# Combine phase: the second expert's weighted rows are summed on the tensor engine together with the shared expert's output, with the matching semaphore counts and scalar-engine order

A Trainium2 kernel in raw Bass, reviewed for correctness before it was run.

## The reference

~~~python
import numpy as np
import jax
import jax.numpy as jnp
def _softmax(x, axis=-1):
    return jax.nn.softmax(x, axis=axis)
def _gelu(x):
    return jax.nn.gelu(x, approximate=True)
def _silu(x):
    return jax.nn.silu(x)
def _sigmoid(x):
    return jax.nn.sigmoid(x)
def _layernorm(x, axis=-1, eps=1e-05):
    m = jnp.mean(x, axis=axis, keepdims=True)
    v = jnp.var(x, axis=axis, keepdims=True)
    return (x - m) / jnp.sqrt(v + eps)
def _scatter_add(tgt, idx, src, axis=0):
    return tgt.at[idx].add(src)
def _segment_sum(src, seg, n):
    return jax.ops.segment_sum(src, seg, n)
kernel_name = 'mk_flamingo_gated_d1_seqx_r8_338a50'
def setup_inputs(seed: int=0):
    np.random.seed(seed)
    _w = jnp.asarray
    def _rec_inputs():
        import jax
        import jax.numpy as jnp
        _rk = jax.random.key(seed)
        x = 7.22e-05 + 1 * jax.random.normal(jax.random.fold_in(_rk, 1), (128, 64, 128), jnp.float32)
        _lenS = 64 - jax.random.randint(jax.random.fold_in(_rk, 7), (128,), 0, max(1, 64 // 4) + 1, jnp.int32)
        _lenS2 = 64 - jax.random.randint(jax.random.fold_in(_rk, 8), (128,), 0, max(1, 64 // 4) + 1, jnp.int32)
        _ctx_1024P = jax.random.normal(jax.random.fold_in(_rk, 11), (128, 16, 128), jnp.float32)
        _ctx_1024c = jax.random.dirichlet(jax.random.fold_in(_rk, 511), 0.3 * jnp.ones((16,), jnp.float32), (128, 64))
        _ctx_1024t = jnp.einsum('bsk,bkd->bsd', _ctx_1024c, _ctx_1024P)
        _ctx_1024t = _ctx_1024t * jax.lax.rsqrt(jnp.mean(jnp.square(_ctx_1024t)) + 1e-12) * 0.953939
        ctx_1024 = 4.13588e-05 + 0.999923 * (_ctx_1024t + 0.3 * jax.random.normal(jax.random.fold_in(_rk, 611), (128, 64, 128), jnp.float32))
        _validS = jnp.arange(64)[None, :] < _lenS[:, None]
        _validS2 = jnp.arange(64)[None, :] < _lenS2[:, None]
        _causal = jnp.tril(jnp.ones((64, 64), dtype=bool))
        mask_1x1xSxS2_ff0 = jnp.where(jnp.ones((1, 1, 64, 64), dtype=bool), 0.0, -1000000000.0).astype(jnp.float32)
        mask_BxS2_ik0 = jnp.where(jnp.broadcast_to(_validS2[:, :], (128, 64)), 0, 1).astype(jnp.int32)
        _g = jax.random.normal(jax.random.fold_in(_rk, 9001), (2, 1), jnp.float32)
        _g = jnp.sign(_g) * jnp.maximum(jnp.abs(_g), 1.0) + (_g == 0) * 1.0
        g_xattn = _g[0]
        g_ffn = _g[1]
        return (x, ctx_1024, mask_1x1xSxS2_ff0, mask_BxS2_ik0, g_xattn, g_ffn)
    x, ctx_1024, mask_1x1xSxS2_ff0, mask_BxS2_ik0, g_xattn, g_ffn = _rec_inputs()
    def _L0_xattn_setup():
        import jax, jax.numpy as jnp
        import numpy as np
        H = 16
        D_MODEL = 128
        D_K = D_MODEL // H
        B, S = (4, 256)
        def _split_heads(x):
            b, s, _ = x.shape
            return x.reshape(b, s, H, D_K).transpose(0, 2, 1, 3)
        key = jax.random.key(seed)
        ks = jax.random.split(key, 12)
        scale = 1.0 / np.sqrt(D_MODEL)
        inp = {'query': jax.random.normal(ks[0], (B, S, D_MODEL), jnp.float32), 'key_in': jax.random.normal(ks[1], (B, S, D_MODEL), jnp.float32), 'value': jax.random.normal(ks[2], (B, S, D_MODEL), jnp.float32), 'src_mask': jnp.zeros((1, 1, S, S), jnp.float32), 'pad_mask': jax.random.randint(ks[3], (B, S), 0, 2, jnp.int32), 'Wq': jax.random.normal(ks[4], (D_MODEL, D_MODEL), jnp.float32) * scale, 'bq': jnp.zeros((D_MODEL,), jnp.float32), 'Wk': jax.random.normal(ks[5], (D_MODEL, D_MODEL), jnp.float32) * scale, 'bk': jnp.zeros((D_MODEL,), jnp.float32), 'Wv': jax.random.normal(ks[6], (D_MODEL, D_MODEL), jnp.float32) * scale, 'bv': jnp.zeros((D_MODEL,), jnp.float32), 'Wo': jax.random.normal(ks[7], (D_MODEL, D_MODEL), jnp.float32) * scale, 'bo': jnp.zeros((D_MODEL,), jnp.float32)}
        return inp
    _L0_xattn_all = _L0_xattn_setup()
    _L0_xattn_in = {k: v for k, v in _L0_xattn_all.items() if k in ('Wq', 'bq', 'Wk', 'bk', 'Wv', 'bv', 'Wo', 'bo')}
    del _L0_xattn_all
    def _L0_ffn_setup():
        import jax, jax.numpy as jnp
        import numpy as np
        E = 8
        K = 2
        LN_EPS = 1e-05
        def _expert_ffn(x, w1, b1, gate, w2, b2):
            h = jax.nn.gelu((x @ w1 + b1) * gate, approximate=False)
            return h @ w2 + b2
        key = jax.random.key(seed)
        B, S, D, F = (4, 256, 128, 512)
        F2 = F // 2
        ks = jax.random.split(key, 8)
        s = 0.02
        return {'hidden_states': jax.random.normal(ks[0], (B, S, D), jnp.float32), 'router_w': jax.random.normal(ks[1], (D, E), jnp.float32) * s, 'router_b': jnp.zeros((E,), jnp.float32), 'w1': jax.random.normal(ks[2], (E, D, F), jnp.float32) * s, 'b1': jnp.zeros((E, F), jnp.float32), 'gate': jnp.ones((E, F), jnp.float32), 'w2': jax.random.normal(ks[3], (E, F, D), jnp.float32) * s, 'b2': jnp.zeros((E, D), jnp.float32), 'sw1': jax.random.normal(ks[4], (D, F2), jnp.float32) * s, 'sb1': jnp.zeros((F2,), jnp.float32), 'sgate': jnp.ones((F2,), jnp.float32), 'sw2': jax.random.normal(ks[5], (F2, D), jnp.float32) * s, 'sb2': jnp.zeros((D,), jnp.float32), 'shared_weight': jnp.float32(0.5), 'ln_g': jnp.ones((D,), jnp.float32), 'ln_b': jnp.zeros((D,), jnp.float32)}
    _L0_ffn_all = _L0_ffn_setup()
    _L0_ffn_in = {k: v for k, v in _L0_ffn_all.items() if k in ('router_w', 'router_b', 'w1', 'b1', 'gate', 'w2', 'b2', 'sw1', 'sb1', 'sgate', 'sw2', 'sb2', 'shared_weight', 'ln_g', 'ln_b')}
    del _L0_ffn_all
    return {'x': x, 'ctx_1024': ctx_1024, 'mask_1x1xSxS2_ff0': mask_1x1xSxS2_ff0, 'mask_BxS2_ik0': mask_BxS2_ik0, 'g_xattn': g_xattn, 'g_ffn': g_ffn, 'L0_xattn_Wq': _L0_xattn_in['Wq'], 'L0_xattn_bq': _L0_xattn_in['bq'], 'L0_xattn_Wk': _L0_xattn_in['Wk'], 'L0_xattn_bk': _L0_xattn_in['bk'], 'L0_xattn_Wv': _L0_xattn_in['Wv'], 'L0_xattn_bv': _L0_xattn_in['bv'], 'L0_xattn_Wo': _L0_xattn_in['Wo'], 'L0_xattn_bo': _L0_xattn_in['bo'], 'L0_ffn_router_w': _L0_ffn_in['router_w'], 'L0_ffn_router_b': _L0_ffn_in['router_b'], 'L0_ffn_w1': _L0_ffn_in['w1'], 'L0_ffn_b1': _L0_ffn_in['b1'], 'L0_ffn_gate': _L0_ffn_in['gate'], 'L0_ffn_w2': _L0_ffn_in['w2'], 'L0_ffn_b2': _L0_ffn_in['b2'], 'L0_ffn_sw1': _L0_ffn_in['sw1'], 'L0_ffn_sb1': _L0_ffn_in['sb1'], 'L0_ffn_sgate': _L0_ffn_in['sgate'], 'L0_ffn_sw2': _L0_ffn_in['sw2'], 'L0_ffn_sb2': _L0_ffn_in['sb2'], 'L0_ffn_shared_weight': _L0_ffn_in['shared_weight'], 'L0_ffn_ln_g': _L0_ffn_in['ln_g'], 'L0_ffn_ln_b': _L0_ffn_in['ln_b']}
def reference(x, ctx_1024, mask_1x1xSxS2_ff0, mask_BxS2_ik0, g_xattn, g_ffn, L0_xattn_Wq, L0_xattn_bq, L0_xattn_Wk, L0_xattn_bk, L0_xattn_Wv, L0_xattn_bv, L0_xattn_Wo, L0_xattn_bo, L0_ffn_router_w, L0_ffn_router_b, L0_ffn_w1, L0_ffn_b1, L0_ffn_gate, L0_ffn_w2, L0_ffn_b2, L0_ffn_sw1, L0_ffn_sb1, L0_ffn_sgate, L0_ffn_sw2, L0_ffn_sb2, L0_ffn_shared_weight, L0_ffn_ln_g, L0_ffn_ln_b):
    import jax
    import jax.numpy as jnp
    def _L0_xattn_ref(query, key_in, value, src_mask, pad_mask, Wq, bq, Wk, bk, Wv, bv, Wo, bo):
        import jax, jax.numpy as jnp
        import numpy as np
        H = 16
        D_MODEL = 128
        D_K = D_MODEL // H
        B, S = (4, 256)
        def _split_heads(x):
            b, s, _ = x.shape
            return x.reshape(b, s, H, D_K).transpose(0, 2, 1, 3)
        q = _split_heads(query @ Wq.T + bq)
        k = _split_heads(key_in @ Wk.T + bk)
        v = _split_heads(value @ Wv.T + bv)
        scores = jnp.einsum('bhqd,bhkd->bhqk', q, k) / jnp.sqrt(jnp.float32(D_K))
        pm = pad_mask[:, None, None, :]
        scores = jnp.where(pm == 0, jnp.float32(-1000000000.0), scores)
        scores = scores + src_mask
        p_attn = jax.nn.softmax(scores, axis=-1)
        x = jnp.einsum('bhqk,bhkd->bhqd', p_attn, v)
        x = x.transpose(0, 2, 1, 3).reshape(query.shape[0], -1, H * D_K)
        return x @ Wo.T + bo
    def _L0_ffn_ref(hidden_states, router_w, router_b, w1, b1, gate, w2, b2, sw1, sb1, sgate, sw2, sb2, shared_weight, ln_g, ln_b):
        import jax, jax.numpy as jnp
        import numpy as np
        E = 8
        K = 2
        LN_EPS = 1e-05
        def _expert_ffn(x, w1, b1, gate, w2, b2):
            h = jax.nn.gelu((x @ w1 + b1) * gate, approximate=False)
            return h @ w2 + b2
        x = hidden_states
        logits = jnp.einsum('bsd,de->bse', x, router_w) + router_b
        probs = jax.nn.softmax(logits, axis=-1)
        topk_p, topk_i = jax.lax.top_k(probs, K)
        topk_p = topk_p / jnp.sum(topk_p, axis=-1, keepdims=True)
        combine = jnp.sum(jax.nn.one_hot(topk_i, E, dtype=x.dtype) * topk_p[..., None], axis=-2)
        moe = jnp.zeros_like(x)
        for e in range(E):
            moe = moe + combine[..., e:e + 1] * _expert_ffn(x, w1[e], b1[e], gate[e], w2[e], b2[e])
        shared = _expert_ffn(x, sw1, sb1, sgate, sw2, sb2) * jax.nn.sigmoid(shared_weight)
        y = moe + shared
        mu = jnp.mean(y, axis=-1, keepdims=True)
        var = jnp.var(y, axis=-1, keepdims=True)
        return (y - mu) * jax.lax.rsqrt(var + LN_EPS) * ln_g + ln_b
    x = x + jnp.tanh(g_xattn[0]) * _L0_xattn_ref(_layernorm(x, axis=-1), ctx_1024, ctx_1024, mask_1x1xSxS2_ff0, mask_BxS2_ik0, L0_xattn_Wq, L0_xattn_bq, L0_xattn_Wk, L0_xattn_bk, L0_xattn_Wv, L0_xattn_bv, L0_xattn_Wo, L0_xattn_bo)
    x = x + jnp.tanh(g_ffn[0]) * _L0_ffn_ref(_layernorm(x, axis=-1), L0_ffn_router_w, L0_ffn_router_b, L0_ffn_w1, L0_ffn_b1, L0_ffn_gate, L0_ffn_w2, L0_ffn_b2, L0_ffn_sw1, L0_ffn_sb1, L0_ffn_sgate, L0_ffn_sw2, L0_ffn_sb2, L0_ffn_shared_weight, L0_ffn_ln_g, L0_ffn_ln_b)
    return x
_drawn_inputs = setup_inputs
def setup_inputs(seed=0):
    import zlib
    import numpy as np
    out = dict(_drawn_inputs(seed))
    spreads = {'L0_xattn_bq': (0.0, 0.1),
     'L0_xattn_bk': (0.0, 0.1),
     'L0_xattn_bv': (0.0, 0.1),
     'L0_xattn_bo': (0.0, 0.1),
     'L0_ffn_router_b': (0.0, 0.1),
     'L0_ffn_b1': (0.0, 0.1),
     'L0_ffn_gate': (1.0, 0.2),
     'L0_ffn_b2': (0.0, 0.1),
     'L0_ffn_sb1': (0.0, 0.1),
     'L0_ffn_sgate': (1.0, 0.2),
     'L0_ffn_sb2': (0.0, 0.1),
     'L0_ffn_ln_g': (1.0, 0.2),
     'L0_ffn_ln_b': (0.0, 0.1)}
    factors = {}
    for name, (base, spread) in spreads.items():
        noise = np.random.default_rng([zlib.crc32(name.encode()), seed]).standard_normal(out[name].shape)
        drawn = base * np.exp(spread * noise) if base else spread * noise
        out[name] = jnp.asarray(drawn.astype(out[name].dtype))
    for name, factor in factors.items():
        out[name] = (out[name] * factor).astype(out[name].dtype)
    return out
~~~

## The kernel before

This version passed the check below.

Parts that the change does not touch are left out, as marked.

~~~python
from contextlib import ExitStack
import numpy as np
import concourse.bass as bass
from concourse import mybir
from concourse.alu_op_type import AluOpType as ALU
ACT = mybir.ActivationFunctionType
F32 = mybir.dt.float32
BF16 = mybir.dt.bfloat16
I32 = mybir.dt.int32
F32R = mybir.dt.float32r
X = mybir.AxisListType.X
P = 128
D = 128
H = 16
DK = D // H
HG = 32 // DK
NG = H // HG
S = 64
E = 8
F = 512
FS = 256
QT = 4
QW = QT * D
VS = 48
ROW = D + 2
SL = 256
NEG = -1.0e9
EPS = 1e-5
RSQRT_MAGIC = float(0x5F3759DF)
LN_STEPS = 14
RA_STEPS = 12
RB_STEPS = 5
C_ID = 0
C_TRI = C_ID + P
C_JM = C_TRI + P
C_REV = C_JM + HG
C_BASE = C_REV + QT * E
C_PART = C_BASE + E
C_EXP = C_PART + 1
C_TOKEN = C_EXP + E
# ... lines 41 to 45 left out
def product(pe, out, a, b):
    (ah, al), (bh, bl) = a, b
    pe.matmul(out, ah, bh, start=True, stop=False)
    pe.matmul(out, ah, bl, start=False, stop=False)
    return pe.matmul(out, al, bh, start=False, stop=True)
def steps_listed(NT):
    return 2 * NT * P // SL + E + 3
def constants(NT):
    c = np.zeros((P, C_TOKEN + NT + steps_listed(NT)), np.float32)
    p = np.arange(P)
    c[:, C_ID:C_ID + P] = np.eye(P)
    c[:, C_TRI:C_TRI + P] = p[:, None] < p[None, :]
    c[:, C_JM:C_JM + HG] = (p[:, None] % 32) // DK == np.arange(HG)[None, :]
    c[:, C_REV:C_REV + QT * E] = np.tile(E - np.arange(E), QT)
# ... lines 60 to 65 left out
def bass_kernel(nc, a, out):
    NT = a["x"].shape[0] // 2
    TOK = NT * P
    REGION = TOK + SL
    assert NT % (2 * QT) == 0
    lists = nc.dram_tensor("expert_lists", [E * REGION + 3 * SL, ROW], F32).ap()
    results = nc.dram_tensor("expert_results", [2 * TOK + (E + 1) * SL, D], F32).ap()
# ... lines 73 to 80 left out
def tools(nc, ctx):
    def sb(name, shape, dt=F32):
        return ctx.enter_context(nc.sbuf_tensor(name, shape, dt))
    def sem(name):
        return ctx.enter_context(nc.semaphore(name))
# ... lines 86 to 88 left out
def shared_memory(nc, ctx, NT):
# ... lines 90 to 93 left out
    m.weight = sb("weight", [P, NT, 2])
    m.cst = sb("cst", [P, C_TOKEN + NT + steps_listed(NT)])
    m.gates = sb("gates", [P, 4])
    m.count = sb("count", [P, E])
# ... lines 98 to 100 left out
    m.sw1 = sb("sw1", [P, FS])
    m.sw2 = sb("sw2", [P, FS // P, D])
    m.scols = sb("scols", [P, 3, FS // P])
    m.sb2_row = sb("sb2_row", [P, D])
    m.ln_row = sb("ln_row", [P, 2, D])
    m.shared_in = sem("shared_in")
    m.banks = [ctx.enter_context(nc.psum_tensor(f"bank{i}", [P, 512], F32)) for i in range(8)]
# ... lines 108 to 113 left out
def attention(nc, a, NT, lists, m):
    NQ = NT // QT
    x_all, xn2T, weight, cst, gates, count = m.x_all, m.xn2T, m.weight, m.cst, m.gates, m.count
    xn2, slots, scattered, banks = m.xn2, m.slots, m.scattered, m.banks
    x_rows = a["x"].rearrange("b s d -> (b s) d")
    c_rows = a["ctx_1024"].rearrange("b s d -> (b s) d")
    pad_mask = a["mask_BxS2_ik0"]
    with ExitStack() as ctx:
        sb, sem = tools(nc, ctx)
        ident = cst[:, C_ID:C_ID + P]
        rev = cst[:, C_REV:C_REV + QT * E].rearrange("p (t e) -> p t e", t=QT)
        tri_bf = sb("tri_bf", [P, P], BF16)
        ones_bf = sb("ones_bf", [P, P], BF16)
# ... lines 127 to 149 left out
        PT = sb("PT", [P, 2, 8 * P])
# ... lines 151 to 164 left out
        LT = sb("LT", [P, P])
# ... lines 166 to 199 left out
        passed = sem("a_passed")
        def need(eng, s, item, per=1, k=None, total=NT, apart=False):
            k = per if k is None else k
            if isinstance(item, int):
# ... lines 204 to 211 left out
        def exists(item, total):
            return not isinstance(item, int) or 0 <= item < total
        def loop(eng, step, first, last):
            lo, hi = 2, NQ // 2 - 2
            for j in range(first, min(lo, last)):
                step(j)
            if hi > lo:
                with eng.Fori(lo, hi) as j:
                    step(j)
            for j in range(max(hi, lo), last):
                step(j)
        J0, J1 = -1, NQ // 2 + 2
# ... lines 224 to 227 left out
        def _(sp):
            sp.dma_start(cst[:, :], a["consts"]).then_inc(const_in, 16)
            for t, n in ((w_att, "w_att"), (srcm, "src_mask"), (router, "router"), (cols[:, 0:3], "b_att")):
                sp.dma_start(t if n == "b_att" else t[:], a[n]).then_inc(const_in, 16)
# ... lines 232 to 256 left out
            for i, n in enumerate(("sgate", "sb1")):
                sp.dma_start(m.scols[:, i, :], a[n]).then_inc(m.shared_in, 16)
            sp.dma_start(m.sw2[:, :, :], a["sw2"].rearrange("(c f) d -> f c d", f=P)).then_inc(m.shared_in, 16)
            sp.dma_start(m.sb2_row[:, :], a["sb2"].unsqueeze(0).broadcast_to([P, D])).then_inc(m.shared_in, 16)
            for i, n in enumerate(("ln_g", "ln_b")):
                sp.dma_start(m.ln_row[:, i, :], a[n].unsqueeze(0).broadcast_to([P, D])).then_inc(m.shared_in, 16)
        LOADS = 5
        CONSTS = 16 * 7
        def quad_loaded(eng, j, par, dq, apart=False):
            p2, j2 = (par + dq) % 2, j + (par + dq) // 2
            need(eng, quad_in[p2], j2, per=16 * LOADS, total=NQ // 2, apart=apart)
            return p2
        @block.tensor
        def _(pe):
            pe.wait_ge(const_in, CONSTS)
            pe.wait_ge(setup_dve, 4)
            pe.matmul(att_ps[:, 0:D], bv_mat[:, :], wo, start=True, stop=True).then_inc(setup_pe, 1)
            pe.wait_ge(setup_dve, 5)
            pe.wait_ge(setup_pool, 6)
            def scores(n, u, par, q, h):
# ... lines 277 to 280 left out
                for g in (2 * h, 2 * h + 1):
                    for b in range(2):
                        i = pe.matmul(sc_ps[h][b * S:(b + 1) * S, (g % 2) * 256:(g % 2) * 256 + 256],
                                      qg[:, par, g, u * P + b * S:u * P + (b + 1) * S],
                                      kbd[:, par, 2 * u + b].rearrange("p j k -> p (j k)"), start=True, stop=True)
                i.then_inc(scores_done, 1)
            def turn(n, u):
# ... lines 288 to 294 left out
            def project_out(n, u):
                need(pe, aT_ready, n)
                need(pe, x2_ready, n - 1)
                pe.matmul(out_ps[:, 0:D], aT[:, u % 2, :], wo, start=True, stop=True).then_inc(wo_done, 1)
            def step(j):
                for v in range(2 * QT):
# ... lines 301 to 315 left out
                    if u == 1 and exists(q + 1, NQ):
                        need(pe, xT_ready, q + 1, total=NQ)
                        pe.matmul(fa_ps[:, :], wq, xT[:, :], start=True, stop=True).then_inc(q_done, 1)
                    if u == 2 and exists(q - 2, NQ):
                        need(pe, xn2_ready, q - 2, per=QT, total=NQ)
# ... lines 321 to 324 left out
                    if u == 3 and exists(q + 1, NQ):
# ... lines 326 to 328 left out
                        for t in range(QT):
                            i = pe.matmul(fa_ps[:, t * P:(t + 1) * P], cT[:, t * P:(t + 1) * P], wv,
                                          start=True, stop=True)
                        i.then_inc(v_done, 1)
                    if exists(n - 2, NT):
                        turn(n - 2, (u - 2) % QT)
                    if u == 0 and exists(q - 3, NQ):
# ... lines 336 to 338 left out
                        pe.matmul(pre, tri_bf[:, :], oh_bf[:, :, :].rearrange("p t e -> p (t e)"),
                                  start=True, stop=False, skip_group_check=True)
                        for t in range(QT):
                            for t2 in range(t + 1, QT + 1):
                                i = pe.matmul(out_ps[:, P + t2 * E:P + (t2 + 1) * E], ones_bf[:, :],
                                              oh_bf[:, t, :], start=False, stop=(t == QT - 1),
                                              skip_group_check=True)
                        i.then_inc(pref_done, 1)
                    if exists(n - 4, NT):
# ... lines 348 to 356 left out
                    if u == 1 and exists(q + 1, NQ):
                        need(pe, cT_ready, q + 1, total=NQ)
                        pe.matmul(fb_ps[:, :], wk, cT[:, :], start=True, stop=True).then_inc(k_done, 1)
                    if exists(n - 3, NT):
                        if u == 3:
                            need(pe, v_ready, q, per=4, total=NQ)
                        values(n - 3, (u - 3) % QT, par if u == 3 else 1 - par)
                    if u == 2 and exists(q - 2, NQ):
                        need(pe, x2T_ready, q - 2, total=NQ)
                        need(pe, kT_ready, q + 1, total=NQ)
                        for t in range(QT):
                            i = pe.matmul(fb_ps[32 * t:32 * t + 32, 0:P], rw,
                                          x2T[:, par, t * P:(t + 1) * P], start=True, stop=True)
                        i.then_inc(lg_done, 1)
            def values(n, u, par):
                need(pe, PT_ready, n, per=2)
                need(pe, aT_ready, n - 1)
                for c in range(2):
                    for g in range(NG):
                        p = 2 * g + c
                        pe.matmul(att_ps[32 * g:32 * g + 32, P:2 * P], head_ones[:, 16 - 16 * c:48 - 16 * c],
                                  PT[:, u % 2, p * P:(p + 1) * P], start=(c == 0), stop=(c == 1),
                                  skip_group_check=True)
                for b in range(2):
                    for c in range(2):
                        for g in range(NG):
                            p = 2 * g + c
                            i = pe.matmul(att_ps[32 * g:32 * g + 32, b * S:(b + 1) * S],
                                          vb[:, par, u, b, 16 + VS * p - 16 * c:16 + VS * p - 16 * c + 32],
                                          PT[:, u % 2, p * P + b * S:p * P + (b + 1) * S],
                                          start=(c == 0), stop=(c == 1), skip_group_check=True)
                i.then_inc(att_done, 1)
            loop(pe, step, J0, J1)
        @block.vector
        def _(ve):
            ve.wait_ge(const_in, CONSTS)
            ve.tensor_copy(tri_bf[:, :], cst[:, C_TRI:C_TRI + P]).then_inc(setup_dve, 1)
            ve.tensor_copy(count[:, :], cst[:, C_BASE:C_BASE + E]).then_inc(setup_dve, 1)
            ve.tensor_scalar(cols[:, 3:4], cols[:, 0:1], float(DK) ** -0.5, None, ALU.mult).then_inc(setup_dve, 1)
            ve.tensor_copy(bv_mat[:, :], cols[:, 2:3].broadcast_to([P, P])).then_inc(setup_dve, 1)
# ... lines 397 to 444 left out
            def out_stats(n, u):
                need(ve, x2_ready, n, apart=True)
                ve.bn_stats(st2[:, u, :], x_all[:, cols_of(n)]).then_inc(stats2, 1)
            def in_stats(j, par, q, dq):
                quad_loaded(ve, j, par, dq, apart=True)
                for t in range(QT):
                    ve.bn_stats(st1[:, t, :], x_all[:, cols_of((q + dq) * QT + t)]).then_inc(stats1, 1)
            def norms(i, q):
                if i > 1:
                    need(ve, ln_step, q + 2, per=LN_STEPS, k=i - 1, total=NQ + 4)
                if i == 1:
                    need(ve, stats1, q + 2, per=QT, total=NQ)
                    need(ve, stats2, q - 2, per=QT, total=NQ)
                    need(ve, xn2_ready, q - 3, per=QT, total=NQ)
                    need(ve, xn_ready, q + 1, per=QT, total=NQ, apart=True)
                    for t in range(QT):
                        ve.bn_aggr(mv[:, t, :], st1[:, t, :])
# ... lines 462 to 519 left out
            def route_b(i, q, par):
# ... lines 521 to 547 left out
                elif i == 6:
                    need(ve, xn2_ready, q, per=QT, total=NQ)
                    ve.tensor_scalar(xn2[:, par, :, D], r_m[:, 1], -1.0, float(E), ALU.mult, ALU.add)
                    ve.tensor_copy(xn2[:, par, :, D + 1], cst[:, bass.ds(q * QT + C_TOKEN, QT)])
                else:
                    need(ve, rb_step, q, per=RB_STEPS, k=4, total=NQ)
# ... lines 554 to 560 left out
            NORMS_AT = (((1,), (2,), (3,), (4,), (5,), (6,), (7,), (8,)),
                        ((9,), (10,), (11,), (12,), (13,), (14,), (), ()))
            ROUTE_A_AT = ((0,), (1, 2), (3, 4), (5,), (6, 7), (8, 9), (10, 11), (12,))
# ... lines 564 to 608 left out
        def _(ac):
# ... lines 610 to 614 left out
            def step(j):
                for v in range(2 * QT):
# ... lines 617 to 664 left out
                    if u == 2 and exists(q + 1, NQ):
                        need(ac, kT_ready, q + 1, total=NQ)
                        for i in range(HG):
                            dst = kbd[:, 1 - par, :, i, :]
                            ac.activation(dst, kT[:, :].rearrange("p (b k) -> p b k", k=S), ACT.Copy,
                                          scale=cst[:, C_JM + i:C_JM + i + 1]).then_inc(k_ready, 1)
                    if u == 3 and exists(q + 1, NQ):
                        need(ac, v_done, q + 1, total=NQ)
# ... lines 673 to 682 left out
        def _(po):
# ... lines 684 to 693 left out
            def scatter(q, par, which):
                need(po, rb_step, q, per=RB_STEPS, total=NQ, apart=True)
                scatter_rows(po, lists, m, par, which)
            def step(j):
                for v in range(2 * QT):
# ... lines 699 to 706 left out
                    if u == 0 and exists(q + 1, NQ):
                        p2 = quad_loaded(po, j, par, 1)
                        need(po, kT_ready, q, total=NQ, apart=True)
                        po.tensor_scalar(keep[:, :], pad_k[:, p2, :], 0, 0.0, ALU.is_equal, ALU.is_equal).then_inc(keep_ready, 1)
                        po.tensor_scalar(mask[:, p2], pad_q[:, p2], 0, NEG, ALU.is_equal, ALU.mult).then_inc(mask_tmp, 1)
                        need(po, mask_tmp, q + 1, total=NQ)
                        po.tensor_tensor(mask[:, p2], mask[:, p2], srcm[:, :].unsqueeze(1).broadcast_to([P, QT, S]),
                                         ALU.add).then_inc(mask_ready, 1)
                        need(po, xn_ready, q + 1, per=QT, total=NQ, apart=True)
                        xs = x_all[:, cols_of((q + 1) * QT, QT)].rearrange("p (t d) -> p t d", t=QT)
                        po.tensor_tensor(xs, xs, bo_row[:, :].unsqueeze(1).broadcast_to([P, QT, D]),
# ... lines 718 to 725 left out
def experts(nc, a, NT, REGION, lists, results, m):
    TOK = NT * P
    NQ = NT // QT
    FC = F // P
    HB = FC * SL // 512
    T = steps_listed(NT)
    cst, gates, count, banks = m.cst, m.gates, m.count, m.banks
    sw2, scols, sb2_row, shared_in = m.sw2, m.scols, m.sb2_row, m.shared_in
    with ExitStack() as ctx:
        sb, sem = tools(nc, ctx)
# ... lines 736 to 770 left out
        SHARED_IN = 16 * 7
        HEAD = 8
# ... lines 773 to 787 left out
        def _(sp):
# ... lines 789 to 801 left out
            for i in range(2):
                sp.wait_ge(m.scattered[i], 16 * 2 * QT * (NQ // 2))
            def load(t, par, wait=True):
                at = sp.value_load(row_of[0:1, bass.ds(t, 1)], min_val=0, max_val=E * REGION + 2 * SL)
                if wait:
                    sp.wait_ge(turned, t - 1)
                    sp.wait_ge(meta_read, t - 1)
                sp.dma_start(rows[:, par], lists[bass.ds(at, SL), :].rearrange("(t p) d -> p t d", p=P))\
                  .then_inc(rows_in[par], 16)
            load(0, 0, False)
            load(1, 1, False)
            iterations(sp, lambda t, par, i: load(t + 2, par))
            n = sp.value_load(pairs[0:1, 0:1], min_val=TOK // SL, max_val=(T - 3) // 2)
# ... lines 815 to 818 left out
        def _(pe):
            ident = cst[:, C_ID:C_ID + P]
            def turn(t, par, i):
                pe.wait_ge(rows_in[par], i * 16 + 16)
                if not isinstance(t, int) or t >= 2:
                    pe.wait_ge(rT_ready, t * 2 - 2)
                for h in range(2):
                    last = pe.transpose(t_ps[par][:, h * P:(h + 1) * P], rows[:, par, h, 0:D], ident)
                last.then_inc(turned, 1)
            def first_layer(t, par):
                pe.wait_ge(rT_ready, t * 2 + 2)
# ... lines 830 to 832 left out
                for c in range(FC):
                    last = product(pe, h_ps[par][c // 2][:, (c % 2) * SL:(c % 2 + 1) * SL],
                                   [w1_now[:, par, i, c * P:(c + 1) * P].bitcast(F32R) for i in range(2)],
                                   [rT[:, par, i, :].bitcast(F32R) for i in range(2)])
                    if c % 2:
                        last.then_inc(h_done, 1)
            def second_layer(t, par, e):
                if not isinstance(t, int) or t >= 2:
                    pe.wait_ge(y_ready, t - 1)
                for h in range(2):
                    for c in range(FC):
                        if h == 0:
                            pe.wait_ge(gelued, t * FC + c + 1)
                        last = pe.matmul(y_ps[par][:, h * D:(h + 1) * D], hT[:, par, c, h * P:(h + 1) * P],
                                      w2[:, bass.ds(e, 1), c, :].rearrange("p a d -> p (a d)"),
                                      start=(c == 0), stop=(c == FC - 1))
                last.then_inc(y_done, 1)
            for t in range(2):
                turn(t, t, 0)
# ... lines 852 to 884 left out
        def _(ve):
            ve.wait_ge(shared_in, SHARED_IN)
            ve.tensor_tensor(scols[:, 2, :], scols[:, 0, :], scols[:, 1, :], ALU.mult).then_inc(shared_scaled, 1)
            ve.tensor_scalar(sw2[:, :, :], sw2[:, :, :], gates[:, 2:3], None, ALU.mult).then_inc(shared_scaled, 1)
            ve.tensor_scalar(sb2_row[:, :], sb2_row[:, :], gates[:, 2:3], None, ALU.mult).then_inc(shared_scaled, 1)
            ve.tensor_scalar(m.ln_row[:, :, :], m.ln_row[:, :, :], gates[:, 1:2], None, ALU.mult)\
# ... lines 891 to 897 left out
            def table(part):
                if part == 0:
                    then(ve.tensor_tensor(n, count[:, :], cst[:, C_BASE:C_BASE + E], ALU.subtract))
                    then(ve.tensor_scalar(n, n, float(SL - 1), None, ALU.add))
                    then(ve.tensor_copy(trips[:, :], n))
# ... lines 903 to 909 left out
                elif part == 2:
                    then(ve.tensor_tensor(begun[:, :, :],
                                          cst[:, C_TOKEN + NT:C_TOKEN + NT + T].unsqueeze(2).broadcast_to([P, T, E]),
                                          cum.unsqueeze(1).broadcast_to([P, T, E]), ALU.is_ge))
                    then(ve.tensor_reduce(step_f[:, 0], begun[:, :, :], X, ALU.add))
                    then(ve.tensor_scalar(expert_of[:, :], step_f[:, 0], float(E - 1), None, ALU.min))
                else:
                    then(ve.tensor_tensor(begun[:, :, :], begun[:, :, :], gap.unsqueeze(1).broadcast_to([P, T, E]),
                                          ALU.mult))
                    then(ve.tensor_reduce(step_f[:, 1], begun[:, :, :], X, ALU.add))
                    then(ve.scalar_tensor_tensor(out=row_of[:, :], in0=cst[:, C_TOKEN + NT:C_TOKEN + NT + T],
                                                 scalar=float(SL), in1=step_f[:, 1], op0=ALU.mult, op1=ALU.add))
                    then(ve.tensor_scalar(tf[:, 3, 0:1], cum[:, E - 1:E], 1.0, None, ALU.add))
# ... lines 923 to 957 left out
                ve.tensor_scalar(destf[:, par], meta[:, par, :, 0], step_f[:, 0, bass.ds(t, 1)], -float(TOK),
                                 ALU.is_equal, ALU.mult).then_inc(destf_ready, 1)
                if not isinstance(i, int) or i >= 1:
                    ve.wait_ge(sent[par], i * 32)
                wait_apart(ve, destf_ready, t + 1)
                ve.tensor_tensor(dest[:, par, :, 0], destf[:, par], meta[:, par, :, 1], ALU.add).then_inc(dest_ready, 1)
            ve.wait_ge(table_ready, 1)
            take_weights(0, 0)
            take_rows(0, 0)
            take_weights(1, 1)
            for t in range(2):
                take_meta(t, t, 0)
            take_rows(1, 1)
            take_weights(2, 0)
            def body(t, par, i):
                take_rows(t + 2, par)
                take_weights(t + 3, 1 - par)
                take_dest(t, par, i)
                ve.wait_ge(b2_ready, t + 1)
                ve.wait_ge(y_done, t + 1)
                ve.tensor_tensor(y[:, par], y_ps[par][:, 0:2 * D].rearrange("p (h d) -> p h d", d=D),
                                 b2_now[:, par, 0:D].unsqueeze(1).broadcast_to([P, 2, D]), ALU.add).then_inc(y_ready, 1)
                take_meta(t + 2, par, i + 1)
                if isinstance(t, int) and t < HEAD:
                    for q in range(t * NQ // HEAD, (t + 1) * NQ // HEAD):
                        add_bias(q)
            def add_bias(q):
                xs = m.x_all[:, q * QW:(q + 1) * QW].rearrange("p (t d) -> p t d", t=QT)
                ve.tensor_tensor(xs, xs, m.ln_row[:, 1, :].unsqueeze(1).broadcast_to([P, QT, D]), ALU.add)
            iterations(ve, body, HEAD // 2)
        @block.gpsimd
        def _(po):
            for par in range(2):
                scatter_rows(po, lists, m, par, range(2 * QT))
            po.memset(pad_rows[:, :, :, :], 0.0).then_inc(pads_ready, 1)
            po.wait_ge(pads_ready, 1)
            po.memset(pad_rows[:, :, :, D:D + 1], -1.0)
            for e in range(E + 1):
                for h in range(2):
                    last = po.tensor_scalar(pad_rows[:, e, h, D + 1:ROW], cst[:, C_PART:C_PART + 1],
                                            float(2 * TOK + e * SL + h * P), None, ALU.add)
            last.then_inc(pads_ready, 1)
            po.wait_ge(table_ready, 1)
            def body(t, par, i):
                po.wait_ge(dest_ready, t + 1)
                wait_apart(po, y_ready, t + 1)
                for h in range(2):
                    po.indirect_dma_start(results[:, :], bass.IndirectOffsetOnAxis(ap=dest[:, par, h, :], axis=0),
                                          y[:, par, h, :], None).then_inc(sent[par], 16)
            iterations(po, body)
def combine(nc, a, NT, results, out, m):
    GT = 2 * QT
    GW = GT * D
    H = GT // 2
    NGR = NT // GT
    TOK = NT * P
    SC = FS // P
    x_all, xn2T, weight, ln_row = m.x_all, m.xn2T, m.weight, m.ln_row
    sw1, sw2, scols, banks = m.sw1, m.sw2, m.scols, m.banks
    out_rows = out.rearrange("b s d -> (b s) d")
    with ExitStack() as ctx:
        sb, sem = tools(nc, ctx)
        yin = sb("yin", [P, 2, 2, GT, D])
        second = sb("second", [P, 2, GT, D])
        acc = sb("acc", [P, 3, GT, D])
        normed = sb("normed", [P, 2, GT, D])
        st = sb("st", [P, 2, GT, 6])
        mv = sb("mv3", [P, GT, 2])
        tmp = sb("tmp", [P, 3, GT])
        tmi = sb("tmi", [P, GT], I32)
        rr = sb("rr", [P, 2, 2, GT])
        res = sb("res", [P, 2, GT, D])
        hs = sb("hs", [P, 2, SC, QW])
        sh_ps, sy_ps = [banks[0:2], banks[2:4]], banks[4:8]
        sh_done, sh_gelued, sy_done = (sem("c_" + n) for n in ("sh_done", "sh_gelued", "sy_done"))
        y_in = [sem(f"y_in{i}") for i in range(2)]
        weighed, acc_step, stat_step, n_step, scaled, res_step = (
            sem("c_" + n) for n in ("weighed", "acc_step", "stat_step", "n_step", "scaled", "res_step"))
        stored = [sem(f"stored{i}") for i in range(2)]
        N_STEPS = 14
        A_STEPS = GT + 1
        block = ctx.enter_context(nc.Block())
        def parts(g):
            return [(0, GT)] if g < NGR - 1 else [(0, H), (H, GT)]
        @block.sync
        def _(sp):
            def load(g):
                if g >= 2:
                    sp.wait_ge(acc_step, (g - 1) * A_STEPS)
                for k in range(2):
                    sp.dma_start(yin[:, g % 2, k], results[g * GW + k * TOK:g * GW + k * TOK + GW, :]
                                 .rearrange("(t p) d -> p t d", p=P)).then_inc(y_in[g % 2], 16)
            for g in range(NGR):
                load(g)
        @block.tensor
        def _(pe):
            def hidden(q):
                for c in range(SC):
                    if q >= 2:
                        pe.wait_ge(sh_gelued, (q - 2) * SC + c + 1)
                    pe.matmul(sh_ps[q % 2][c][:, :], sw1[:, c * P:(c + 1) * P], xn2T[:, q * QW:(q + 1) * QW],
                              start=True, stop=True).then_inc(sh_done, 1)
            def shared(q):
                pe.wait_ge(sh_gelued, q * SC + SC)
                if q >= 4:
                    pe.wait_ge(acc_step, (q - 4) // 2 * A_STEPS + (q % 2 + 1) * QT)
                for t in range(QT):
                    for c in range(SC):
                        last = pe.matmul(sy_ps[q % 4][:, t * D:(t + 1) * D], hs[:, q % 2, c, t * P:(t + 1) * P],
                                         sw2[:, c, :], start=(c == 0), stop=(c == SC - 1))
                last.then_inc(sy_done, 1)
            hidden(0)
            for q in range(NGR * 2):
                if q + 1 < NGR * 2:
                    hidden(q + 1)
                shared(q)
        @block.vector
        def _(ve):
            def share(g, t):
                if t == 0:
                    ve.wait_ge(y_in[g % 2], (g // 2) * 32 + 32)
                    if g >= 3:
                        ve.wait_ge(scaled, (g - 2) * GT)
                if t % QT == 0:
                    ve.wait_ge(sy_done, g * 2 + t // QT + 1)
                ve.scalar_tensor_tensor(out=acc[:, g % 3, t, :], in0=yin[:, g % 2, 0, t, :],
                                        scalar=weight[:, g * GT + t, 0:1],
                                        in1=sy_ps[(g * 2 + t // QT) % 4][:, t % QT * D:(t % QT + 1) * D],
                                        op0=ALU.mult, op1=ALU.add).then_inc(acc_step, 1)
            def add_second(g):
                ve.wait_ge(weighed, g * GT + GT)
                ve.wait_ge(acc_step, g * A_STEPS + GT)
                ve.tensor_tensor(acc[:, g % 3], acc[:, g % 3], second[:, g % 2], ALU.add).then_inc(acc_step, 1)
            def stats(g, t):
                if t == 0:
                    ve.wait_ge(acc_step, g * A_STEPS + A_STEPS)
                ve.bn_stats(st[:, g % 2, t, :], acc[:, g % 3, t, :]).then_inc(stat_step, 1)
            def norm(i, g):
                par = g % 2
                v, aa, bb = tmp[:, 0], tmp[:, 1], tmp[:, 2]
                rs, sh = rr[:, par, 0], rr[:, par, 1]
                if g + i > 0:
                    ve.wait_ge(n_step, g * N_STEPS + i)
                if i == 0:
                    if g >= 2:
                        ve.wait_ge(scaled, (g - 1) * GT)
                    ve.wait_ge(stat_step, g * GT + GT)
                    for t in range(GT):
                        ins = ve.bn_aggr(mv[:, t, :], st[:, par, t, :])
                elif i == 1:
                    ins = ve.tensor_scalar(v, mv[:, :, 1], EPS, None, ALU.add)
                elif i == 2:
                    ins = ve.tensor_scalar(tmi[:, :], v.bitcast(I32), 1, None, ALU.logical_shift_right)
                elif i == 3:
                    ins = ve.tensor_scalar(rs.bitcast(I32), tmi[:, :], -1.0, RSQRT_MAGIC, ALU.mult, ALU.add)
                elif i in (4, 7, 10):
                    ins = ve.tensor_tensor(aa, rs, rs, ALU.mult)
                elif i in (5, 8, 11):
                    ins = ve.scalar_tensor_tensor(out=bb, in0=aa, scalar=-0.5, in1=v, op0=ALU.mult, op1=ALU.mult)
                elif i in (6, 9, 12):
                    ins = ve.scalar_tensor_tensor(out=rs, in0=bb, scalar=1.5, in1=rs, op0=ALU.add, op1=ALU.mult)
                else:
                    ins = ve.scalar_tensor_tensor(out=sh, in0=mv[:, :, 0], scalar=-1.0, in1=rs, op0=ALU.mult,
                                                  op1=ALU.mult)
                ins.then_inc(n_step, 1)
            def finish(g):
                for i, (lo, hi) in enumerate(parts(g)):
                    ve.wait_ge(scaled, g * GT + hi)
                    if g >= 2 and i == 0:
                        ve.wait_ge(stored[g % 2], (g // 2) * 16)
                    ve.tensor_tensor(res[:, g % 2, lo:hi], normed[:, g % 2, lo:hi],
                                     ln_row[:, 0, :].unsqueeze(1).broadcast_to([P, hi - lo, D]),
                                     ALU.mult).then_inc(res_step, 1)
                    ve.wait_ge(res_step, g * 2 + 2 * i + 1)
                    ve.tensor_tensor(res[:, g % 2, lo:hi], res[:, g % 2, lo:hi],
                                     x_all[:, (g * GT + lo) * D:(g * GT + hi) * D].rearrange("p (t d) -> p t d", d=D),
                                     ALU.add).then_inc(res_step, 1)
            BEHIND = ((0, 1), (2, 3), (4, 5), (6, 7), (8, 9), (10, 11), (12,), (13,))
            for g in range(NGR):
                for t in range(GT):
                    share(g, t)
                    if g >= 1:
                        for i in BEHIND[t]:
                            norm(i, g - 1)
                add_second(g)
                if g >= 2:
                    finish(g - 2)
                for t in range(GT):
                    stats(g, t)
            for i in range(N_STEPS):
                norm(i, NGR - 1)
            finish(NGR - 2)
            finish(NGR - 1)
        @block.scalar
        def _(ac):
            def weigh(g):
                ac.wait_ge(y_in[g % 2], (g // 2) * 32 + 32)
                if g >= 2:
                    ac.wait_ge(acc_step, (g - 1) * A_STEPS)
                for t in range(GT):
                    ac.activation(second[:, g % 2, t, :], yin[:, g % 2, 1, t, :], ACT.Copy,
                                  scale=weight[:, g * GT + t, 1:2]).then_inc(weighed, 1)
            def scale(g):
                ac.wait_ge(n_step, g * N_STEPS + N_STEPS)
                if g >= 2:
                    ac.wait_ge(res_step, (g - 1) * 2)
                for t in range(GT):
                    ac.activation(normed[:, g % 2, t, :], acc[:, g % 3, t, :], ACT.Identity, bias=rr[:, g % 2, 1, t:t + 1],
                                  scale=rr[:, g % 2, 0, t:t + 1]).then_inc(scaled, 1)
            def store(g):
                for i, (lo, hi) in enumerate(parts(g)):
                    ac.wait_ge(res_step, g * 2 + 2 * i + 2)
                    ac.dma_start(out_rows[g * GW + lo * P:g * GW + hi * P, :].rearrange("(t p) d -> p t d", p=P),
                                 res[:, g % 2, lo:hi]).then_inc(stored[g % 2], 16)
            def gelu(q):
                if q >= 2:
                    ac.wait_ge(sy_done, q - 1)
                for c in range(SC):
                    ac.wait_ge(sh_done, q * SC + c + 1)
                    ac.activation(hs[:, q % 2, c, :], sh_ps[q % 2][c][:, :], ACT.Gelu, bias=scols[:, 2, c:c + 1],
                                  scale=scols[:, 0, c:c + 1]).then_inc(sh_gelued, 1)
            for g in range(2):
                gelu(g * 2)
                gelu(g * 2 + 1)
                weigh(g)
            for g in range(NGR):
                if g + 2 < NGR:
                    gelu(g * 2 + 4)
                    gelu(g * 2 + 5)
                scale(g)
                if g >= 1:
                    store(g - 1)
                if g + 2 < NGR:
                    weigh(g + 2)
            store(NGR - 1)
            for i in range(2):
                ac.wait_ge(stored[i], 8 * NGR + 16 * i)
def build_inputs(inputs):
    g = {k: np.asarray(v) for k, v in inputs.items()}
    f32 = {}
    f32["x"], f32["ctx_1024"] = g["x"], g["ctx_1024"]
    f32["mask_BxS2_ik0"] = g["mask_BxS2_ik0"]
    f32["src_mask"] = np.concatenate([g["mask_1x1xSxS2_ff0"][0, 0]] * 2)
    f32["w_att"] = np.stack([g["L0_xattn_" + n].T for n in ("Wq", "Wk", "Wv", "Wo")], axis=1)
    f32["b_att"] = np.stack([g["L0_xattn_" + n] for n in ("bq", "bk", "bv")], axis=1)
    f32["bo"] = g["L0_xattn_bo"]
    f32["gates"] = np.concatenate([g["g_xattn"], g["g_ffn"], g["L0_ffn_shared_weight"].reshape(1)])
    router = np.zeros((P, 33), np.float32)
    router[:, 0:E] = g["L0_ffn_router_w"]
    for t in range(QT):
        router[32 * t:32 * t + E, 32] = g["L0_ffn_router_b"]
    f32["router"] = router
    for n in ("w1", "b1", "gate", "w2", "b2", "sw1", "sb1", "sgate", "sw2", "sb2", "ln_g", "ln_b"):
        f32[n] = g["L0_ffn_" + n]
    for n in ("b1", "gate"):
        f32[n] = f32[n].reshape(E, F // P, P).transpose(2, 1, 0)
    for n in ("sb1", "sgate"):
        f32[n] = f32[n].reshape(FS // P, P).T
    f32["consts"] = constants(g["x"].shape[0] // 2)
    return {k: np.ascontiguousarray(v) for k, v in f32.items()}
def kernel(**inputs):
    import concourse.bacc as bacc
    from concourse.bass_utils import run_bass_kernel_spmd
    arrays = build_inputs(inputs)
    nc = bacc.Bacc("TRN2", target_bir_lowering=False, num_devices=1)
    a = {n: nc.dram_tensor(f"in_{n}", v.shape, mybir.dt.from_np(v.dtype), kind="ExternalInput").ap()
         for n, v in arrays.items()}
    out = nc.dram_tensor("out", inputs["x"].shape, F32, kind="ExternalOutput").ap()
    bass_kernel(nc, a, out)
    r = run_bass_kernel_spmd(nc, [{f"in_{n}": v for n, v in arrays.items()}], core_ids=[0])
    return r.results[0]["out"]
~~~

## The change

The change takes one full-width vector add per group out of the combine phase. The scalar engine still scales the second expert's rows into `second`. The tensor engine then adds them into the PSUM bank holding the shared expert's output, through an identity matmul, so `share` reads both at once. `A_STEPS` drops to `GT`, the waits that hung on the removed add move to `weighed` and `sy_done`, and `weigh(g + 2)` moves ahead of `scale(g)` so that the tensor engine is fed in time.

~~~diff
--- before.py
+++ after.py
@@ -1034,17 +1034,18 @@
         weighed, acc_step, stat_step, n_step, scaled, res_step = (
             sem("c_" + n) for n in ("weighed", "acc_step", "stat_step", "n_step", "scaled", "res_step"))
         stored = [sem(f"stored{i}") for i in range(2)]
         N_STEPS = 14
-        A_STEPS = GT + 1
+        A_STEPS = GT
         block = ctx.enter_context(nc.Block())
         def parts(g):
             return [(0, GT)] if g < NGR - 1 else [(0, H), (H, GT)]
         @block.sync
         def _(sp):
             def load(g):
                 if g >= 2:
                     sp.wait_ge(acc_step, (g - 1) * A_STEPS)
+                    sp.wait_ge(weighed, (g - 1) * GT)
                 for k in range(2):
                     sp.dma_start(yin[:, g % 2, k], results[g * GW + k * TOK:g * GW + k * TOK + GW, :]
                                  .rearrange("(t p) d -> p t d", p=P)).then_inc(y_in[g % 2], 16)
             for g in range(NGR):
@@ -1062,11 +1063,14 @@
                 if q >= 4:
                     pe.wait_ge(acc_step, (q - 4) // 2 * A_STEPS + (q % 2 + 1) * QT)
                 for t in range(QT):
                     for c in range(SC):
-                        last = pe.matmul(sy_ps[q % 4][:, t * D:(t + 1) * D], hs[:, q % 2, c, t * P:(t + 1) * P],
-                                         sw2[:, c, :], start=(c == 0), stop=(c == SC - 1))
-                last.then_inc(sy_done, 1)
+                        pe.matmul(sy_ps[q % 4][:, t * D:(t + 1) * D], hs[:, q % 2, c, t * P:(t + 1) * P],
+                                  sw2[:, c, :], start=(c == 0), stop=False, skip_group_check=True)
+                pe.wait_ge(weighed, (q + 1) * QT)
+                pe.matmul(sy_ps[q % 4][:, :], m.cst[:, C_ID:C_ID + P],
+                          second[:, q // 2 % 2, q % 2 * QT:(q % 2 + 1) * QT].rearrange("p t d -> p (t d)"),
+                          start=False, stop=True, skip_group_check=True).then_inc(sy_done, 1)
             hidden(0)
             for q in range(NGR * 2):
                 if q + 1 < NGR * 2:
                     hidden(q + 1)
@@ -1083,12 +1087,8 @@
                 ve.scalar_tensor_tensor(out=acc[:, g % 3, t, :], in0=yin[:, g % 2, 0, t, :],
                                         scalar=weight[:, g * GT + t, 0:1],
                                         in1=sy_ps[(g * 2 + t // QT) % 4][:, t % QT * D:(t % QT + 1) * D],
                                         op0=ALU.mult, op1=ALU.add).then_inc(acc_step, 1)
-            def add_second(g):
-                ve.wait_ge(weighed, g * GT + GT)
-                ve.wait_ge(acc_step, g * A_STEPS + GT)
-                ve.tensor_tensor(acc[:, g % 3], acc[:, g % 3], second[:, g % 2], ALU.add).then_inc(acc_step, 1)
             def stats(g, t):
                 if t == 0:
                     ve.wait_ge(acc_step, g * A_STEPS + A_STEPS)
                 ve.bn_stats(st[:, g % 2, t, :], acc[:, g % 3, t, :]).then_inc(stat_step, 1)
@@ -1138,9 +1138,8 @@
                     share(g, t)
                     if g >= 1:
                         for i in BEHIND[t]:
                             norm(i, g - 1)
-                add_second(g)
                 if g >= 2:
                     finish(g - 2)
                 for t in range(GT):
                     stats(g, t)
@@ -1152,9 +1151,9 @@
         def _(ac):
             def weigh(g):
                 ac.wait_ge(y_in[g % 2], (g // 2) * 32 + 32)
                 if g >= 2:
-                    ac.wait_ge(acc_step, (g - 1) * A_STEPS)
+                    ac.wait_ge(sy_done, (g - 1) * 2)
                 for t in range(GT):
                     ac.activation(second[:, g % 2, t, :], yin[:, g % 2, 1, t, :], ACT.Copy,
                                   scale=weight[:, g * GT + t, 1:2]).then_inc(weighed, 1)
             def scale(g):
@@ -1183,13 +1182,12 @@
             for g in range(NGR):
                 if g + 2 < NGR:
                     gelu(g * 2 + 4)
                     gelu(g * 2 + 5)
+                    weigh(g + 2)
                 scale(g)
                 if g >= 1:
                     store(g - 1)
-                if g + 2 < NGR:
-                    weigh(g + 2)
             store(NGR - 1)
             for i in range(2):
                 ac.wait_ge(stored[i], 8 * NGR + 16 * i)
 def build_inputs(inputs):
~~~

## The check

The check is the build for the chip, then a run in the instruction-level simulator with its race detector on. The run must end, and the outputs must be finite and agree with the reference within bounds. The ways it can end:

A. it passes
B. a data race: two accesses to the same memory (SBUF, PSUM or DRAM) that nothing orders, a PSUM bank conflict among them
C. a semaphore race: a wait that different increments can meet, or an increment or clear that is not ordered with a wait and can change what the wait sees
D. deadlock or hang: instructions wait on each other for ever, whether the build finds the cycle, the simulator stops, or the run times out
E. NaN or inf turns up in an output or on the way
F. wrong values: finite, but they differ from the reference by more than the check allows
G. a read of memory that was never written or still holds another tile's data, or an access out of bounds
H. the build refuses the kernel: no space, an operand or instruction that the hardware rules do not allow, or a check of the builder such as low-precision accumulation
I. the chip stops the program with an error

## The review, before the run

Sizes: NT = 64, GT = 8, NGR = 8, QT = 4, SC = 2. Each `sy_ps[q % 4]` is one 2 KiB bank of 512 fp32 columns, holding four 128-column token tiles.

**PSUM accumulation in `shared(q)`: least trusted.** The bank receives eight matmuls with `start=(c == 0)`, in the order t0c0, t0c1, t1c0, ..., t3c1. One 512-column identity matmul with `start=False` follows.

The Trainium skill's "PSUM — Partial Sum Buffer" page says a starting matmul clears the written bits of the whole bank in the quadrants it writes, not only of its own columns. A later non-starting matmul adds where the bit is set and overwrites where it is clear. Here every output covers all 128 partitions, so every quadrant is affected.

Bits after each tile:
- t=0: columns 0–127 are set.
- t=1, c=0: the whole bank is cleared, then 128–255 are set. The data in 0–127 stays, with its bits clear.
- t=2, c=0: only 256–383 remain set.
- t=3, c=0: only 384–511 remain set.

The identity matmul therefore overwrites columns 0–383 with `second` and adds only in 384–511. Three of every four token tiles lose the shared expert's output. The old code was safe because each tile's two-matmul sum was complete before the next start, and nothing accumulated afterwards.

`skip_group_check=True` switches off the group check for these matmuls, so no refusal is expected. The attention code shows the correct form. `pre` starts once, and the following matmuls use `start=False`. The t2 = QT columns appear to lie outside the 32 columns of `pre` and so rely on the bank-wide clear.

**Size of the error.** The shared hidden values pass through `sw2` at scale 0.02 over 256 terms and sigmoid(0.5), giving roughly 0.03 per element. `y` has a spread of roughly 0.1 to 0.15 before the layer norm. The norm magnifies the loss to about 0.2, and |tanh(g_ffn)| is at least 0.76. That is finite and far above rounding.

**`second`.** ACT writes it and PE reads it. PE waits `weighed >= (q + 1) * QT`, which is exactly the four tiles it reads. Reuse waits `sy_done >= (g - 1) * 2`, meaning shared(2g-3) has finished, the last reader of that half. Safe.

**`yin`.** `load(g)` waits `acc_step >= (g - 1) * 8` for VE and the new `weighed >= (g - 1) * GT` for ACT. Both readers of group g-2 are covered.

**`sy_ps` reuse.** q=4 waits acc_step 4, q=5 waits 8, q=6 waits 12. Each matches the shares that read the bank four quads earlier. `sy_done` sits on the last matmul, so VE never reads a bank still being written.

**`hs`.** `gelu(q)` waits `sy_done >= q - 1`, which now comes after the identity matmul as well. Safe.

**`acc`.** `stats` waits g*8+8, which the eight shares supply. Rewriting slot g % 3 still waits for `scaled`.

**Deadlock.** ACT runs gelu 0, 1, weigh 0, gelu 2, 3, weigh 1. gelu(2) needs shared(0), hence weighed 4; gelu(3) needs weighed 8; weigh(0) has already given 8. In loop trip g, gelu(2g+5) needs shared(2g+3), hence weighed 8g+16, which weigh(g+1) gave. weigh(g+2) needs load(g+2), hence share(g), which needs of ACT only earlier gelus, weighs, scales and stores. scale(g) needs the norms run during shares g+1, whose weigh has also run. No cycle.

**Operands.** Identity, `second` and the bank are all fp32, and N = 512 fits one bank. `m.cst` keeps its identity: `experts` uses it as such and no shown line rewrites it. `stored` totals are still 64 and 80.

**NaN and unwritten data.** All 512 columns are written before `share` reads them.

A 5%, B 2%, C 1%, D 2%, E 1%, F 86%, G 1%, H 2%, I 0%.

Forecast: F

## The result

The version gave wrong values.

~~~text
output 0 (128, 64, 128): relative error 1.408e-01 (under 2e-2 is asked for); farthest at (108, 17, 56): -1.5652765035629272 for 0.7466897964477539
~~~

## The repair

A later version passed the same check. Against the failing version:

~~~diff
--- before.py
+++ after.py
@@ -1059,19 +1059,19 @@
                     pe.matmul(sh_ps[q % 2][c][:, :], sw1[:, c * P:(c + 1) * P], xn2T[:, q * QW:(q + 1) * QW],
                               start=True, stop=True).then_inc(sh_done, 1)
             def shared(q):
                 pe.wait_ge(sh_gelued, q * SC + SC)
                 if q >= 4:
                     pe.wait_ge(acc_step, (q - 4) // 2 * A_STEPS + (q % 2 + 1) * QT)
                 for t in range(QT):
                     for c in range(SC):
                         pe.matmul(sy_ps[q % 4][:, t * D:(t + 1) * D], hs[:, q % 2, c, t * P:(t + 1) * P],
-                                  sw2[:, c, :], start=(c == 0), stop=False, skip_group_check=True)
+                                  sw2[:, c, :], start=(t + c == 0), stop=False, skip_group_check=True)
                 pe.wait_ge(weighed, (q + 1) * QT)
                 pe.matmul(sy_ps[q % 4][:, :], m.cst[:, C_ID:C_ID + P],
                           second[:, q // 2 % 2, q % 2 * QT:(q % 2 + 1) * QT].rearrange("p t d -> p (t d)"),
                           start=False, stop=True, skip_group_check=True).then_inc(sy_done, 1)
             hidden(0)
             for q in range(NGR * 2):
                 if q + 1 < NGR * 2:
                     hidden(q + 1)
                 shared(q)
~~~

## Why

**The fault.** In `shared(q)` each of the four token tiles begins its own sum with `start=(c == 0)`. All four sums lie in one bank, `sy_ps[q % 4]`. The new identity matmul, with `start=False`, then tries to add `second` to all 512 columns of that bank.

The Trainium skill's page "PSUM — Partial Sum Buffer" says that a starting matmul clears the written bits of the whole 2 KiB bank, in every quadrant it writes, and leaves the data. A matmul that does not start adds where the bit is set and overwrites where it is clear. Every output here covers 128 partitions, so all quadrants are cleared each time.

**Order of events on the tensor engine, for any q:**
- t=0: its columns 0–127 are summed over c and their bits are set.
- t=1, c=0: the bank's bits are cleared and those of 128–255 set. Columns 0–127 keep correct data but lose their bits.
- t=2, c=0 and t=3, c=0 do the same to the tiles before them.
- After the eight matmuls all 512 columns hold the right shared output, but only 384–511 have their bits set.
- The identity matmul adds in 384–511 and overwrites 0–383 with `second`.

`share` then reads the bank as `in1`. For `t % QT` of 0, 1 and 2 it gets `second` alone, so the shared expert's product with `sw2` is missing from 48 of the 64 token tiles. The layer norm runs on the wrong sum. Everything stays finite and every wait is met, so the run ends and only the comparison objects.

**The message.** The farthest element is (108, 17, 56). Its token row is 108 · 64 + 17 = 6929 = 54 · 128 + 17, so token tile 54. That tile is g = 6, t = 6, hence q = 13 and `t % QT` = 2, with columns 256–383: one of the overwritten parts. This fits, although one element alone would not prove it.

Before the change the same `start=(c == 0)` did no harm. Each tile's two-matmul sum was complete before the next start, and nothing was accumulated into the bank afterwards.

**The repair.** It changes one expression, to `start=(t + c == 0)`. Only the first matmul into the bank clears the bits, including those left by the bank's previous use. The c=0 matmuls of t = 1, 2, 3 find their own columns clear, overwrite and set the bits. The c=1 matmuls add. When the identity matmul comes, all 512 bits are set and it adds everywhere. This is a cure: the order of work is unchanged, and the arithmetic becomes the intended one.

The repaired version keeps everything else in the change and passes: `A_STEPS = GT`, the wait on `weighed` in `load`, the wait on `sy_done` in `weigh`, the earlier `weigh(g + 2)` and the removed `add_second`. None of these causes the failure.

**Not settled.** No run shows the bank's bits or a per-tile error. The definition of the relative error is not printed, so 1.408e-01 cannot be derived exactly. Whether the group check would have objected without `skip_group_check=True` was not run, and the repair keeps that flag.

## On a chip

Yes, the values would be wrong on the chip too, without any error raised. The skill's PSUM page reports as measured on trn2 that a second starting matmul clears an earlier group's bits in the same bank and quadrant, so that group's next non-starting matmul overwrites its sum. The kernel itself was not shown running on a chip.

## The review in hindsight

The review named the fault and its letter. The deciding step was to follow the written bits through the eight matmuls, tile by tile, ending at "only 384–511 remain set". From there it read off that the identity matmul "overwrites columns 0–383 with `second`".

It also asked why the same start flags were safe before, and found the answer in what follows them: nothing accumulated into the bank afterwards. The place of the farthest element, `t % QT` = 2, lies in the range it named.

Its clearing of the semaphore counts, the reuse of `second` and `yin`, and the scalar engine's new order is borne out: the repaired version keeps all of them and passes. The size estimate, about 0.2 after the norm, was for a typical element, and no run shows that figure. The farthest element is off by about 2.3; the forecast needed only an error well above the bound.

## What to carry to other kernels

When a change adds an accumulating matmul to a PSUM bank that several earlier groups have filled, follow the written bits and not only the data. Every starting matmul clears the bits of its whole bank in the quadrants it writes, so finished sums beside it will be overwritten by a later non-starting matmul onto their columns, unless their bits have been set again. Where such a later matmul is to add over several groups' columns, a safe form is that in each fill every quadrant used is started once, by the first matmul into it, and that the other groups' first matmuls there land on clear bits in disjoint columns. Start flags that were harmless while nothing accumulated afterwards must be checked again.
